# Cleanup of the Perceiver-layer kernel: unused names removed, long lines wrapped, and the tensor engine's waits around the weight-scale and coupling products restated

A Trainium2 kernel in raw Bass, reviewed for correctness before it was run.

## The reference

~~~python
import numpy as np
import jax
import jax.numpy as jnp
def _softmax(x, axis=-1):
    return jax.nn.softmax(x, axis=axis)
def _gelu(x):
    return jax.nn.gelu(x, approximate=True)
def _silu(x):
    return jax.nn.silu(x)
def _sigmoid(x):
    return jax.nn.sigmoid(x)
def _layernorm(x, axis=-1, eps=1e-05):
    m = jnp.mean(x, axis=axis, keepdims=True)
    v = jnp.var(x, axis=axis, keepdims=True)
    return (x - m) / jnp.sqrt(v + eps)
def _scatter_add(tgt, idx, src, axis=0):
    return tgt.at[idx].add(src)
def _segment_sum(src, seg, n):
    return jax.ops.segment_sum(src, seg, n)
kernel_name = 'mk_perceiver_d1_seqx_r2_0c1513'
def setup_inputs(seed: int=0):
    np.random.seed(seed)
    _w = jnp.asarray
    def _rec_inputs():
        import jax
        import jax.numpy as jnp
        _rk = jax.random.key(seed)
        x = 7.22e-05 + 1 * jax.random.normal(jax.random.fold_in(_rk, 1), (16, 64, 512), jnp.float32)
        _lenS = 64 - jax.random.randint(jax.random.fold_in(_rk, 7), (16,), 0, max(1, 64 // 4) + 1, jnp.int32)
        _lenS2 = 512 - jax.random.randint(jax.random.fold_in(_rk, 8), (16,), 0, max(1, 512 // 4) + 1, jnp.int32)
        _ctx_1024P = jax.random.normal(jax.random.fold_in(_rk, 11), (16, 16, 512), jnp.float32)
        _ctx_1024c = jax.random.dirichlet(jax.random.fold_in(_rk, 511), 0.3 * jnp.ones((16,), jnp.float32), (16, 512))
        _ctx_1024t = jnp.einsum('bsk,bkd->bsd', _ctx_1024c, _ctx_1024P)
        _ctx_1024t = _ctx_1024t * jax.lax.rsqrt(jnp.mean(jnp.square(_ctx_1024t)) + 1e-12) * 0.953939
        ctx_1024 = 2.81802e-05 + 1.00001 * (_ctx_1024t + 0.3 * jax.random.normal(jax.random.fold_in(_rk, 611), (16, 512, 512), jnp.float32))
        return (x, ctx_1024)
    x, ctx_1024 = _rec_inputs()
    def _L0_xattn_setup():
        import jax, jax.numpy as jnp
        import numpy as np
        B, T, S, D = (4, 1024, 2048, 512)
        TOP_K = 32
        def _read(query, mem_state, top_k, Wq, bq, Wk, bk, Wv, bv, Wo, bo):
            b, t, d = query.shape
            s = mem_state.shape[1]
            scale = 1.0 / np.sqrt(d)
            q = query @ Wq.T + bq
            k = mem_state @ Wk.T + bk
            v = mem_state @ Wv.T + bv
            scores = jnp.einsum('btd,bsd->bts', q, k) * scale
            if top_k < s:
                vals, idx = jax.lax.top_k(scores, top_k)
                b_ix = jnp.arange(b)[:, None, None]
                t_ix = jnp.arange(t)[None, :, None]
                masked = jnp.full_like(scores, -jnp.inf)
                scores = masked.at[b_ix, t_ix, idx].set(vals)
            attn = jax.nn.softmax(scores, axis=-1)
            ctx = jnp.einsum('bts,bsd->btd', attn, v)
            return ctx @ Wo.T + bo
        key = jax.random.key(seed)
        ks = jax.random.split(key, 12)
        std = 0.02
        inp = {'query': jax.random.normal(ks[0], (B, T, D), dtype=jnp.float32), 'mem_state': jax.random.normal(ks[1], (B, S, D), dtype=jnp.float32), 'top_k': TOP_K, 'Wq': jax.random.normal(ks[2], (D, D), dtype=jnp.float32) * std, 'bq': jnp.zeros((D,), dtype=jnp.float32), 'Wk': jax.random.normal(ks[3], (D, D), dtype=jnp.float32) * std, 'bk': jnp.zeros((D,), dtype=jnp.float32), 'Wv': jax.random.normal(ks[4], (D, D), dtype=jnp.float32) * std, 'bv': jnp.zeros((D,), dtype=jnp.float32), 'Wo': jax.random.normal(ks[5], (D, D), dtype=jnp.float32) * std, 'bo': jnp.zeros((D,), dtype=jnp.float32)}
        return inp
    _L0_xattn_all = _L0_xattn_setup()
    _L0_xattn_in = {k: v for k, v in _L0_xattn_all.items() if k in ('Wq', 'bq', 'Wk', 'bk', 'Wv', 'bv', 'Wo', 'bo')}
    del _L0_xattn_all
    def _L0_attn_setup():
        import jax, jax.numpy as jnp
        import numpy as np
        import math
        B, N, D, H, G = (4, 1024, 512, 16, 1024)
        HD = D // H
        MAX_SEQ = 1024
        STRIDE = (G - 1) / max(MAX_SEQ - 1, 1)
        def _forward(x, Wqkvg, bqkvg, wave_frequency, wave_damping, wave_phase, field_coupling, Wout, bout):
            b, n, d = x.shape
            qkvg = x @ Wqkvg.T + bqkvg
            q, k, v, gate_raw = jnp.split(qkvg, 4, axis=-1)
            to_heads = lambda t: t.reshape(b, n, H, HD).transpose(0, 2, 1, 3)
            q, k, v = (to_heads(q), to_heads(k), to_heads(v))
            seq_pos = jnp.arange(n, dtype=jnp.float32)
            field_pos = jnp.clip(seq_pos * STRIDE, 0.0, G - 2)
            idx_lo = jnp.clip(field_pos.astype(jnp.int32), 0, G - 2)
            idx_hi = idx_lo + 1
            frac = jnp.clip(field_pos - idx_lo.astype(jnp.float32), 0.0, 1.0)
            w_lo = (1.0 - frac)[None, None, :, None]
            w_hi = frac[None, None, :, None]
            q_feat = jax.nn.elu(q) + 1.0
            k_feat = jax.nn.elu(k) + 1.0
            deposit = k_feat * v
            field = jnp.zeros((b, H, G, HD), deposit.dtype)
            field = field.at[:, :, idx_lo, :].add(deposit * w_lo)
            field = field.at[:, :, idx_hi, :].add(deposit * w_hi)
            t = jnp.arange(G, dtype=jnp.float32)
            alpha = jax.nn.softplus(wave_damping)[:, None]
            omega = wave_frequency[:, None]
            phi = wave_phase[:, None]
            kernels = jnp.exp(-alpha * t[None, :]) * jnp.cos(omega * t[None, :] + phi)
            kernels = kernels / jnp.clip(jnp.sum(jnp.abs(kernels), axis=1, keepdims=True), 1e-08)
            kernel_fft = jnp.fft.rfft(kernels, n=2 * G, axis=-1)
            field_fft = jnp.fft.rfft(field, n=2 * G, axis=2)
            convolved = jnp.fft.irfft(field_fft * kernel_fft[None, :, :, None], n=2 * G, axis=2)[:, :, :G, :]
            coupling = jax.nn.softmax(field_coupling, axis=-1)
            field_c = jnp.einsum('ij,bjgd->bigd', coupling, convolved)
            gathered = field_c[:, :, idx_lo, :] * w_lo + field_c[:, :, idx_hi, :] * w_hi
            wave_output = q_feat * gathered
            gate = jax.nn.sigmoid(gate_raw).reshape(b, n, H, HD).transpose(0, 2, 1, 3)
            output = (wave_output * gate).transpose(0, 2, 1, 3).reshape(b, n, d)
            return output @ Wout.T + bout
        key = jax.random.key(seed)
        ks = jax.random.split(key, 5)
        x = jax.random.normal(ks[0], (B, N, D), jnp.float32)
        Wqkvg = jax.random.normal(ks[1], (4 * D, D), jnp.float32) * 0.02
        Wqkvg = Wqkvg.at[3 * D:].set(0.0)
        bqkvg = jnp.concatenate([jnp.zeros(3 * D, jnp.float32), jnp.full((D,), 2.0, jnp.float32)])
        wave_frequency = jnp.linspace(0.3, 4.0, H, dtype=jnp.float32)
        wave_damping = jnp.linspace(-3.0, 0.5, H, dtype=jnp.float32)
        wave_phase = jnp.linspace(0.0, math.pi, H, dtype=jnp.float32)
        field_coupling = jnp.eye(H, dtype=jnp.float32) + jax.random.normal(ks[2], (H, H), jnp.float32) * 0.01
        Wout = jax.random.normal(ks[3], (D, D), jnp.float32) * 0.02
        bout = jnp.zeros(D, jnp.float32)
        return dict(x=x, Wqkvg=Wqkvg, bqkvg=bqkvg, wave_frequency=wave_frequency, wave_damping=wave_damping, wave_phase=wave_phase, field_coupling=field_coupling, Wout=Wout, bout=bout)
    _L0_attn_all = _L0_attn_setup()
    _L0_attn_in = {k: v for k, v in _L0_attn_all.items() if k in ('Wqkvg', 'bqkvg', 'wave_frequency', 'wave_damping', 'wave_phase', 'field_coupling', 'Wout', 'bout')}
    del _L0_attn_all
    def _L0_ffn_setup():
        import jax, jax.numpy as jnp
        import numpy as np
        EMB = 512
        FF = 4 * EMB
        def _ternary(w):
            scale = jnp.maximum(jnp.mean(jnp.abs(w)), 1e-08)
            w_t = jnp.clip(jnp.round(w / scale), -1.0, 1.0)
            return w + jax.lax.stop_gradient(w_t - w)
        key = jax.random.key(seed)
        kx, k1, k2, kb1, kb2 = jax.random.split(key, 5)
        x = jax.random.normal(kx, (4, 1024, EMB), dtype=jnp.float32)
        lim1 = 1.0 / np.sqrt(EMB)
        lim2 = 1.0 / np.sqrt(FF)
        W1 = jax.random.uniform(k1, (FF, EMB), jnp.float32, -lim1, lim1)
        b1 = jax.random.uniform(kb1, (FF,), jnp.float32, -lim1, lim1)
        W2 = jax.random.uniform(k2, (EMB, FF), jnp.float32, -lim2, lim2)
        b2 = jax.random.uniform(kb2, (EMB,), jnp.float32, -lim2, lim2)
        return {'x': x, 'W1': W1, 'b1': b1, 'W2': W2, 'b2': b2}
    _L0_ffn_all = _L0_ffn_setup()
    _L0_ffn_in = {k: v for k, v in _L0_ffn_all.items() if k in ('W1', 'b1', 'W2', 'b2')}
    del _L0_ffn_all
    return {'x': x, 'ctx_1024': ctx_1024, 'L0_xattn_Wq': _L0_xattn_in['Wq'], 'L0_xattn_bq': _L0_xattn_in['bq'], 'L0_xattn_Wk': _L0_xattn_in['Wk'], 'L0_xattn_bk': _L0_xattn_in['bk'], 'L0_xattn_Wv': _L0_xattn_in['Wv'], 'L0_xattn_bv': _L0_xattn_in['bv'], 'L0_xattn_Wo': _L0_xattn_in['Wo'], 'L0_xattn_bo': _L0_xattn_in['bo'], 'L0_attn_Wqkvg': _L0_attn_in['Wqkvg'], 'L0_attn_bqkvg': _L0_attn_in['bqkvg'], 'L0_attn_wave_frequency': _L0_attn_in['wave_frequency'], 'L0_attn_wave_damping': _L0_attn_in['wave_damping'], 'L0_attn_wave_phase': _L0_attn_in['wave_phase'], 'L0_attn_field_coupling': _L0_attn_in['field_coupling'], 'L0_attn_Wout': _L0_attn_in['Wout'], 'L0_attn_bout': _L0_attn_in['bout'], 'L0_ffn_W1': _L0_ffn_in['W1'], 'L0_ffn_b1': _L0_ffn_in['b1'], 'L0_ffn_W2': _L0_ffn_in['W2'], 'L0_ffn_b2': _L0_ffn_in['b2']}
def reference(x, ctx_1024, L0_xattn_Wq, L0_xattn_bq, L0_xattn_Wk, L0_xattn_bk, L0_xattn_Wv, L0_xattn_bv, L0_xattn_Wo, L0_xattn_bo, L0_attn_Wqkvg, L0_attn_bqkvg, L0_attn_wave_frequency, L0_attn_wave_damping, L0_attn_wave_phase, L0_attn_field_coupling, L0_attn_Wout, L0_attn_bout, L0_ffn_W1, L0_ffn_b1, L0_ffn_W2, L0_ffn_b2):
    import jax
    import jax.numpy as jnp
    def _L0_xattn_ref(query, mem_state, top_k, Wq, bq, Wk, bk, Wv, bv, Wo, bo):
        import jax, jax.numpy as jnp
        import numpy as np
        B, T, S, D = (4, 1024, 2048, 512)
        TOP_K = 32
        def _read(query, mem_state, top_k, Wq, bq, Wk, bk, Wv, bv, Wo, bo):
            b, t, d = query.shape
            s = mem_state.shape[1]
            scale = 1.0 / np.sqrt(d)
            q = query @ Wq.T + bq
            k = mem_state @ Wk.T + bk
            v = mem_state @ Wv.T + bv
            scores = jnp.einsum('btd,bsd->bts', q, k) * scale
            if top_k < s:
                vals, idx = jax.lax.top_k(scores, top_k)
                b_ix = jnp.arange(b)[:, None, None]
                t_ix = jnp.arange(t)[None, :, None]
                masked = jnp.full_like(scores, -jnp.inf)
                scores = masked.at[b_ix, t_ix, idx].set(vals)
            attn = jax.nn.softmax(scores, axis=-1)
            ctx = jnp.einsum('bts,bsd->btd', attn, v)
            return ctx @ Wo.T + bo
        return _read(query, mem_state, top_k, Wq, bq, Wk, bk, Wv, bv, Wo, bo)
    def _L0_attn_ref(x, Wqkvg, bqkvg, wave_frequency, wave_damping, wave_phase, field_coupling, Wout, bout):
        import jax, jax.numpy as jnp
        import numpy as np
        import math
        B, N, D, H, G = (4, 1024, 512, 16, 1024)
        HD = D // H
        MAX_SEQ = 1024
        STRIDE = (G - 1) / max(MAX_SEQ - 1, 1)
        def _forward(x, Wqkvg, bqkvg, wave_frequency, wave_damping, wave_phase, field_coupling, Wout, bout):
            b, n, d = x.shape
            qkvg = x @ Wqkvg.T + bqkvg
            q, k, v, gate_raw = jnp.split(qkvg, 4, axis=-1)
            to_heads = lambda t: t.reshape(b, n, H, HD).transpose(0, 2, 1, 3)
            q, k, v = (to_heads(q), to_heads(k), to_heads(v))
            seq_pos = jnp.arange(n, dtype=jnp.float32)
            field_pos = jnp.clip(seq_pos * STRIDE, 0.0, G - 2)
            idx_lo = jnp.clip(field_pos.astype(jnp.int32), 0, G - 2)
            idx_hi = idx_lo + 1
            frac = jnp.clip(field_pos - idx_lo.astype(jnp.float32), 0.0, 1.0)
            w_lo = (1.0 - frac)[None, None, :, None]
            w_hi = frac[None, None, :, None]
            q_feat = jax.nn.elu(q) + 1.0
            k_feat = jax.nn.elu(k) + 1.0
            deposit = k_feat * v
            field = jnp.zeros((b, H, G, HD), deposit.dtype)
            field = field.at[:, :, idx_lo, :].add(deposit * w_lo)
            field = field.at[:, :, idx_hi, :].add(deposit * w_hi)
            t = jnp.arange(G, dtype=jnp.float32)
            alpha = jax.nn.softplus(wave_damping)[:, None]
            omega = wave_frequency[:, None]
            phi = wave_phase[:, None]
            kernels = jnp.exp(-alpha * t[None, :]) * jnp.cos(omega * t[None, :] + phi)
            kernels = kernels / jnp.clip(jnp.sum(jnp.abs(kernels), axis=1, keepdims=True), 1e-08)
            kernel_fft = jnp.fft.rfft(kernels, n=2 * G, axis=-1)
            field_fft = jnp.fft.rfft(field, n=2 * G, axis=2)
            convolved = jnp.fft.irfft(field_fft * kernel_fft[None, :, :, None], n=2 * G, axis=2)[:, :, :G, :]
            coupling = jax.nn.softmax(field_coupling, axis=-1)
            field_c = jnp.einsum('ij,bjgd->bigd', coupling, convolved)
            gathered = field_c[:, :, idx_lo, :] * w_lo + field_c[:, :, idx_hi, :] * w_hi
            wave_output = q_feat * gathered
            gate = jax.nn.sigmoid(gate_raw).reshape(b, n, H, HD).transpose(0, 2, 1, 3)
            output = (wave_output * gate).transpose(0, 2, 1, 3).reshape(b, n, d)
            return output @ Wout.T + bout
        return _forward(x, Wqkvg, bqkvg, wave_frequency, wave_damping, wave_phase, field_coupling, Wout, bout)
    def _L0_ffn_ref(x, W1, b1, W2, b2):
        import jax, jax.numpy as jnp
        import numpy as np
        EMB = 512
        FF = 4 * EMB
        def _ternary(w):
            scale = jnp.maximum(jnp.mean(jnp.abs(w)), 1e-08)
            w_t = jnp.clip(jnp.round(w / scale), -1.0, 1.0)
            return w + jax.lax.stop_gradient(w_t - w)
        h = jnp.einsum('bsd,fd->bsf', x, _ternary(W1)) + b1
        h = jax.nn.gelu(h, approximate=False)
        out = jnp.einsum('bsf,df->bsd', h, _ternary(W2)) + b2
        return out
    x = x + _L0_xattn_ref(_layernorm(x, axis=-1), ctx_1024, 32, L0_xattn_Wq, L0_xattn_bq, L0_xattn_Wk, L0_xattn_bk, L0_xattn_Wv, L0_xattn_bv, L0_xattn_Wo, L0_xattn_bo)
    x = x + _L0_attn_ref(_layernorm(x, axis=-1), L0_attn_Wqkvg, L0_attn_bqkvg, L0_attn_wave_frequency, L0_attn_wave_damping, L0_attn_wave_phase, L0_attn_field_coupling, L0_attn_Wout, L0_attn_bout)
    x = x + _L0_ffn_ref(_layernorm(x, axis=-1), L0_ffn_W1, L0_ffn_b1, L0_ffn_W2, L0_ffn_b2)
    return x
_drawn_inputs = setup_inputs
def setup_inputs(seed=0):
    import zlib
    import numpy as np
    out = dict(_drawn_inputs(seed))
    spreads = {'L0_xattn_bq': (0.0, 0.316),
     'L0_xattn_bk': (0.0, 2.0),
     'L0_xattn_bv': (0.0, 0.1),
     'L0_xattn_bo': (0.0, 0.1),
     'L0_attn_bout': (0.0, 0.1)}
    factors = {'L0_attn_bqkvg': 4.116,
     'L0_attn_wave_frequency': 3.682,
     'L0_attn_wave_damping': 3.894,
     'L0_attn_field_coupling': 6.928,
     'L0_ffn_b1': 52.281,
     'L0_ffn_b2': 64.0}
    for name, (base, spread) in spreads.items():
        noise = np.random.default_rng([zlib.crc32(name.encode()), seed]).standard_normal(out[name].shape)
        drawn = base * np.exp(spread * noise) if base else spread * noise
        out[name] = jnp.asarray(drawn.astype(out[name].dtype))
    for name, factor in factors.items():
        out[name] = (out[name] * factor).astype(out[name].dtype)
    return out
~~~

## The kernel before

This version passed the check below.

Parts that the change does not touch are left out, as marked.

~~~python
from contextlib import ExitStack
import concourse.bass as bass
from concourse import mybir
F32 = mybir.dt.float32
F32R = mybir.dt.float32r
I8 = mybir.dt.int8
ALU = mybir.AluOpType
ACT = mybir.ActivationFunctionType
AX = mybir.AxisListType
P = 128
B, T, D = 16, 64, 512
S = 512
SC = S // P
H = 16
HD = D // H
E8 = 8
G = 1024
FF = 2048
NT = B * T // P
DC = D // P
FC = FF // P
HALF = 512
EPS = 1e-5
SCALE = float(D) ** -0.5
KEEP = 32
GONE = -3.0e38
TWO_PI = 6.283185307179586
PI_HI = 6.28125
PI_MID = 0.0019350051879882812
PI_LO = TWO_PI - PI_HI - PI_MID
ROUND = 12582912.0
NC = G // P
CT = T + NC
def perceiver_kernel(nc, x, ctx, wq, wk, wv, woT, bo, wgT, bg, freq, damp, phase, coup, woutT, bout, w1T, w2T, b2,
                     small, out):
    st = ExitStack()
    with st:
        def sb(name, shape, dt=F32):
            return st.enter_context(nc.sbuf_tensor(name, shape, dt))
        def sem(name):
            return st.enter_context(nc.semaphore(name))
        def region(*layouts):
# ... lines 43 to 52 left out
            for layout in layouts:
# ... lines 54 to 56 left out
                with ExitStack() as short:
                    made.append([short.enter_context(nc.sbuf_tensor(*t)) for t in layout])
# ... lines 59 to 62 left out
        resid = sb("resid", [P, NT, D])
        xt_hi = sb("xt_hi", [P, DC, B * T], F32R)
        xt_lo = sb("xt_lo", [P, DC, B * T], F32R)
        (w1t, w2t), (xn6, bias_x, habs, cpr) = region(
            [("w1t", [P, DC, FF], I8), ("w2t", [P, FC, D], I8)],
            [("xn6", [P, NT - 2, D], F32), ("bias_x", [P, D], F32), ("habs", [P, H, NC], F32), ("cpr", [P, P], F32)])
        kern = sb("kern", [P, H, T])
        rnorm = sb("rnorm", [P, H])
        mix_hi = sb("mix_hi", [P, P], F32R)
        mix_lo = sb("mix_lo", [P, P], F32R)
        ident = sb("ident", [P, P])
        ones = sb("ones", [P, 1])
        mask8 = sb("mask8", [P, E8])
        fold = sb("fold", [P, T])
        xn = sb("xn", [P, 2, D])
        ln_s = sb("ln_s", [P, 3 * NT, 6])
        ln_mv = sb("ln_mv", [P, 3 * NT, 2])
        ln_ve = sb("ln_ve", [P, 3 * NT])
        ln_rs = sb("ln_rs", [P, 3 * NT])
        ln_nb = sb("ln_nb", [P, 3 * NT])
        neg_half = sb("neg_half", [P, 1])
        half_pi = sb("half_pi", [P, 1])
        b1c = sb("b1c", [P, FC])
        bqg = sb("bqg", [P, 2, DC])
        cols = sb("cols", [P, 3, DC])
        qbias = sb("qbias", [P, DC])
        bqbk = sb("bqbk", [P, 1])
        ctok = sb("ctok", [P, NT])
        mx8 = sb("mx8", [P, KEEP // 8, 8])
        nmax = sb("nmax", [P, 1])
        rsum = sb("rsum", [P, 1])
        rinv = sb("rinv", [P, NT])
        wabs = sb("wabs", [P, 8])
        wtot = sb("wtot", [P, 2])
        winv = sb("winv", [P, 4])
        (w1raw,), (ctxr,), (wgraw,), (qfT, conv) = region(
            [("w1raw", [P, DC, FF], F32)],
            [("ctxr", [P, 4, SC, D], F32)],
            [("wgraw", [P, 4, DC, D], F32)],
            [("qfT", [P, DC, B * T], F32), ("conv", [P, NT, D], F32)])
        (w2raw,), (nat_hi, nat_lo), (wk_hi, wk_lo, wv_hi, wv_lo), (toe_hi, toe_lo, woutraw, bias_o), \
            (wave_hi, wave_lo) = region(
            [("w2raw", [P, FC, D], F32)],
            [("nat_hi", [P, 2, SC, D], F32R), ("nat_lo", [P, 2, SC, D], F32R)],
            [("wk_hi", [P, DC, D], F32R), ("wk_lo", [P, DC, D], F32R),
             ("wv_hi", [P, DC, D], F32R), ("wv_lo", [P, DC, D], F32R)],
            [("toe_hi", [P, H, P], F32R), ("toe_lo", [P, H, P], F32R), ("woutraw", [P, DC, D], F32),
             ("bias_o", [P, D], F32)],
            [("wave_hi", [P, DC, B * T], F32R), ("wave_lo", [P, DC, B * T], F32R)])
        (m1_hi, m1_lo), (mt_hi, mt_lo), (wgq_hi, wgq_lo), (wout_hi, wout_lo) = region(
            [("m1_hi", [P, DC, D], F32R), ("m1_lo", [P, DC, D], F32R)],
            [("mt_hi", [P, 4, S], F32R), ("mt_lo", [P, 4, S], F32R)],
            [("wgq_hi", [P, DC, D], F32R), ("wgq_lo", [P, DC, D], F32R)],
            [("wout_hi", [P, DC, D], F32R), ("wout_lo", [P, DC, D], F32R)])
        (wqraw, wkraw), (qT,), (wgg_hi, wgg_lo) = region(
            [("wqraw", [P, DC, D], F32), ("wkraw", [P, DC, D], F32)],
            [("qT", [P, DC, B * T], F32)],
            [("wgg_hi", [P, DC, D], F32R), ("wgg_lo", [P, DC, D], F32R)])
        ((wvo_hi, wvo_lo, s_t, work, prob, at, amsb, amt_hi, amt_lo, qs),
         (targ, tdec, unread, _, wvraw, woraw, wpar, wtmp, cpl, tpos, unread8),
         (k_raw, v_raw),
         (dep_hi, dep_lo, bkb, bvb),
         (cvt_hi, cvt_lo, gate, bias_2, w1s, w2s, g32, g_hi, g_lo)) = region(
            [("wvo_hi", [P, DC, D], F32R), ("wvo_lo", [P, DC, D], F32R),
             ("s_t", [P, S], F32), ("work", [P, S], F32), ("prob", [P, S], F32), ("at", [P, 2, SC, P], F32R),
             ("amsb", [P, D], F32), ("amt_hi", [P, D], F32R), ("amt_lo", [P, D], F32R),
             ("qs", [P, DC, 2, P], F32R)],
            [("targ", [P, H, CT], F32), ("tdec", [P, H, CT], F32), ("unread", [P, D], F32),
             ("rest_below_wvo", [P, 2 * DC * D - 2 * H * CT - D], F32),
             ("wvraw", [P, DC, D], F32), ("woraw", [P, DC, D], F32), ("wpar", [P, 3, H], F32),
             ("wtmp", [P, 6, H], F32), ("cpl", [P, H], F32), ("tpos", [P, CT], F32), ("unread8", [P, FF], I8)],
            [("k_raw", [P, NT, D], F32), ("v_raw", [P, NT, D], F32)],
            [("dep_hi", [P, NT, D], F32R), ("dep_lo", [P, NT, D], F32R),
# ... lines 136 to 139 left out
        bank = [st.enter_context(nc.psum_tensor(f"bank{n}", [P, 512], F32)) for n in range(8)]
# ... lines 141 to 153 left out
        qbias_ps, qbias_ok, u_ps, bqbk_ok, ctok_sum, ctok_ok, xbias_ps, xbias_ok, xres_ok = map(sem, (
            "qbias_ps", "qbias_ok", "u_ps", "bqbk_ok", "ctok_sum", "ctok_ok", "xbias_ps", "xbias_ok", "xres_ok"))
        abs_ok, abssum_ps, scale_ok, w2_scaled, tern_ok = map(sem, (
            "abs_ok", "abssum_ps", "scale_ok", "w2_scaled", "tern_ok"))
        q_ps, q_ok = sem("q_ps"), sem("q_ok")
        sp_u, turns_ok, arg_ok, cos_ok, dec_ok, kern_ok, norm_ps, norm_ok, kern_cut = map(sem, (
            "sp_u", "turns_ok", "arg_ok", "cos_ok", "dec_ok", "kern_ok", "norm_ps", "norm_ok", "kern_cut"))
        cmax_ok, cexp_ok, cpr_ok, coup_ps, mix_ok = map(sem, ("cmax_ok", "cexp_ok", "cpr_ok", "coup_ps", "mix_ok"))
        ctx_turned, mt_hi_ok, mt_lo_ok, mt_used = map(sem, ("ctx_turned", "mt_hi_ok", "mt_lo_ok", "mt_used"))
        nat_hi_ok, nat_lo_ok, qs_ok, cross_ok, scores_ok = map(sem, (
# ... lines 164 to 187 left out
        def dep_view(buf, h):
            return buf[:, :, :].rearrange("p n (c h e) -> p n c h e", c=DC, h=H)[:, :, :, h, :]
        def token(t):
            return slice(t * P, t * P + P)
        def half(h):
# ... lines 193 to 207 left out
        def _(sp):
# ... lines 209 to 224 left out
            for b in range(B):
                if b < 4:
                    sp.wait_ge(tern_ok, b + 1)
                for h in range(2):
                    if b >= 4:
# ... lines 230 to 251 left out
        def _(pool):
            steps = [0]
            def link(ins):
                steps[0] += 1
                ins.then_inc(pool_step, 1)
                pool.wait_ge(pool_step, steps[0])
            link(pool.memset(ident[:, :], 0.0))
            pool.affine_select(out=ident[:, :], in_=ident[:, :], compare_op=ALU.not_equal, fill=1.0, base=0,
                               pattern=[[-1, P]], channel_multiplier=1).then_inc(consts, 1)
            pool.memset(neg_half[:, :], -0.5).then_inc(consts, 1)
            pool.memset(half_pi[:, :], TWO_PI / 4).then_inc(consts, 1)
            pool.memset(ones[:, :], 1.0).then_inc(consts, 1)
            pool.wait_ge(consts, 4)
            pool.tensor_tensor(fold[:, :], ident[:, 0:T], ident[:, T:P], ALU.add).then_inc(consts, 1)
            pool.wait_ge(consts, 5)
            for q in range(2):
                if q:
                    pool.wait_ge(tpos_ok, q)
                pool.iota(tpos[q * T:q * T + T, 0:T], pattern=[[1, T]], base=0, channel_multiplier=-1,
                          allow_small_or_imprecise_dtypes=True).then_inc(tpos_ok, 1)
            pool.wait_ge(tpos_ok, 2)
            pool.iota(tpos[:, T:CT], pattern=[[P, NC]], base=0, channel_multiplier=1,
                      allow_small_or_imprecise_dtypes=True).then_inc(tpos_ok, 1)
            def bc(row):
                return row.unsqueeze(2).to_broadcast([P, H, CT])
# ... lines 277 to 318 left out
            for i in range(NT + 4):
# ... lines 320 to 333 left out
                nat_lo_part(i - 1, 1)
            def split_lo(n, lo, raw, hi):
                pool.wait_ge(wg_hi_ok[n], 1)
                pool.tensor_tensor(lo, raw, f(hi), ALU.subtract).then_inc(wg_lo_ok[n], 1)
            split_lo(2, wgq_lo[:, :, :], wgraw[:, 2, :, :], wgq_hi[:, :, :])
            split_lo(3, wgg_lo[:, :, :], wgraw[:, 3, :, :], wgg_hi[:, :, :])
# ... lines 340 to 373 left out
                    pool.wait_ge(ln_ready, 2 * NT + t + 1)
                    pool.tensor_tensor(resid[:, t, :], resid[:, t, :], bias_2[:, :], ALU.add).then_inc(b2_ok, 1)
        @block.scalar
        def _(act):
            def ln_apply(n, t, to):
                act.wait_ge(ln_rstd, 2 * n + 2)
                act.activation(to, resid[:, t, :], ACT.Identity, bias=ln_nb[:, n:n + 1],
                               scale=ln_rs[:, n:n + 1]).then_inc(ln_ready, 1)
            def xt_part(n, t, src):
                act.wait_ge(xn_turned, n + 1)
                act.activation(xt_hi[:, :, token(t)], src[:, :].rearrange("p (c n) -> p c n", c=DC),
                               ACT.Copy).then_inc(xt_hi_ok, 1)
            act.wait_ge(sp_u, 1)
            act.activation(wtmp[:, 1, :], wtmp[:, 0, :], ACT.Exp, scale=-1.0).then_inc(sp_u, 1)
            act.wait_ge(cmax_ok, 1)
            act.activation(cpl[0:H, :], cpl[0:H, :], ACT.Exp, bias=nmax[0:H, :], scale=1.0,
                           accum_out=rsum[0:H, :]).then_inc(cexp_ok, 1)
            def m1_hi_part(e):
                act.wait_ge(m1_ps, e + 1)
                act.activation(m1_hi[:, e, :], bank[e][:, :], ACT.Copy).then_inc(m1_hi_ok, 1)
            def wvo_hi_part(d):
                act.wait_ge(wvo_ps, d + 1)
                act.activation(wvo_hi[:, d, :], bank[2 + d % 2][:, :], ACT.Copy).then_inc(wvo_hi_ok, 1)
            def abs_part(n, raw, w_in, k):
                act.wait_ge(w_in, 16)
                if n or k:
                    act.wait_ge(abs_ok, 4 * n + k)
                act.activation(unread8[:, :], raw[:, :, :].rearrange("p c n -> p (c n)")[:, k * FF:k * FF + FF], ACT.Abs,
                               accum_out=wabs[:, 4 * n + k:4 * n + k + 1]).then_inc(abs_ok, 1)
            def first_tiles(ts):
                for t in ts:
                    ln_apply(t, t, first_xn(t))
            def first_xt(ts):
                for t in ts:
                    xt_part(t, t, turn_bank(t))
            first_tiles((0, 1, 2, 3))
            m1_hi_part(0)
            m1_hi_part(1)
            first_tiles((4, 5))
            m1_hi_part(2)
            m1_hi_part(3)
            first_tiles((6, 7))
            first_xt(range(NT))
            for k in range(4):
                abs_part(0, w1raw, w1_in, k)
            act.wait_ge(arg_ok, 1)
            act.wait_ge(consts, 5)
            act.activation(targ[:, :, :], targ[:, :, :], ACT.Sin, bias=half_pi[:, :], scale=-1.0).then_inc(cos_ok, 1)
            act.wait_ge(dec_ok, 1)
            act.activation(tdec[:, :, :], tdec[:, :, :], ACT.Exp, scale=-1.0).then_inc(cos_ok, 1)
            act.wait_ge(qbias_ok, DC)
            for n in range(2 * DC):
                act.wait_ge(q_ps, n + 1)
                act.activation(qT[:, n // 2, half(n % 2)], q_bank(n)[:, :], ACT.Identity,
                               bias=qbias[:, n // 2:n // 2 + 1], scale=1.0).then_inc(q_ok, 1)
# ... lines 429 to 434 left out
                if n == 5:
                    act.wait_ge(scale_ok, 2)
                    for k in (2, 3):
                        v = w2raw[:, :, :].rearrange("p c n -> p (c n)")[:, k * FF:k * FF + FF]
                        act.activation(v, v, ACT.Copy, scale=winv[:, 3:4]).then_inc(w2_scaled, 1)
            for d in range(1, DC):
# ... lines 441 to 444 left out
            for i in range(NT + 4):
# ... lines 446 to 452 left out
                def am_part(pair, par):
                    if 0 <= pair < NT:
                        b = 2 * pair + par
                        act.wait_ge(am_ps, b + 1)
                        if b:
                            act.wait_ge(amt_ps, b)
                        act.activation(amsb[:, :], bank[4 + par][:, :], ACT.Copy).then_inc(am_ok, 1)
                def nat_hi_part(pair, par, cs):
                    if 0 <= pair < NT:
                        b = 2 * pair + par
                        if cs[0] == 0:
# ... lines 464 to 466 left out
                            else:
                                act.wait_ge(tern_ok, 8)
                        for c in cs:
                            act.activation(nat_hi[:, par, c, :], ctxr[:, b % 4, c, :], ACT.Copy).then_inc(nat_hi_ok, 1)
# ... lines 471 to 524 left out
                if i == NT + 1:
                    split_hi(1, wv_hi[:, :, :])
                cross(i, 0)
            act.wait_ge(mt_used, 4 * B)
# ... lines 529 to 568 left out
            for n in range(2 * DC + 1):
# ... lines 570 to 580 left out
                if n:
                    c, tokens = piece(n - 1)
                    act.wait_ge(wave_ok, n)
                    act.activation(wave_hi[:, c, tokens], qfT[:, c, tokens], ACT.Copy).then_inc(wave_hi_ok, 1)
                if n == 0:
                    act.wait_ge(wout_in, 16)
                    act.wait_ge(wq_ps, 2 * DC)
                    act.activation(wout_hi[:, :, :], woutraw[:, :, :], ACT.Copy).then_inc(wout_hi_ok, 1)
            ln3(0)
            ln3(1)
# ... lines 591 to 602 left out
        def _(dve):
# ... lines 604 to 618 left out
            def xt_lo_part(n, t, src):
                dve.wait_ge(xt_hi_ok, n + 1)
                dve.tensor_tensor(xt_lo[:, :, token(t)], src[:, :].rearrange("p (c n) -> p c n", c=DC),
                                  f(xt_hi[:, :, token(t)]), ALU.subtract).then_inc(xt_lo_ok, 1)
            dve.wait_ge(par_in, 64)
            dve.tensor_reduce(nmax[0:H, :], cpl[0:H, :], AX.X, ALU.max, negate=True).then_inc(cmax_ok, 1)
            d, u, z, z2, q, a = (wtmp[:, n, :] for n in range(6))
            absolute(d, wpar[:, 1, :]).then_inc(sp_u, 1)
# ... lines 627 to 639 left out
            link(dve.tensor_scalar(cpl[0:H, :], cpl[0:H, :], rinv[0:H, 0:1], None, ALU.mult))
            dve.tensor_copy(cpr[0:H, :].rearrange("p (h e) -> p h e", e=E8),
                            cpl[0:H, :].unsqueeze(2).to_broadcast([H, H, E8])).then_inc(cpr_ok, 1)
            dve.wait_ge(consts, 5)
            dve.tensor_reduce(mask8[:, :], ident[:, :].rearrange("p (h e) -> p e h", e=E8), AX.X,
                              ALU.add).then_inc(cpr_ok, 1)
            def m1_lo_part(e):
# ... lines 647 to 699 left out
            def scale_of(n, sums):
                dve.wait_ge(abssum_ps, n + 1)
                link(dve.tensor_scalar(winv[:, n:n + 1], sums, 1.0 / (FF * D), 1e-8, ALU.mult, ALU.max))
                dve.reciprocal(winv[:, n + 2:n + 3], winv[:, n:n + 1]).then_inc(scale_ok, 1)
                dve.wait_ge(scale_ok, n + 1)
            def wvo_lo_part(d):
                dve.wait_ge(wvo_hi_ok, d + 1)
                dve.tensor_tensor(wvo_lo[:, d, :], bank[2 + d % 2][:, :], f(wvo_hi[:, d, :]),
                                  ALU.subtract).then_inc(wvo_lo_ok, 1)
            def ternary(n, raw, to, k):
                v = raw[:, :, :].rearrange("p c n -> p (c n)")[:, k * FF:k * FF + FF]
                if n and k >= 2:
# ... lines 712 to 714 left out
                dve.tensor_scalar(to[:, :, :].rearrange("p c n -> p (c n)")[:, k * FF:k * FF + FF], v, 1.0, -1.0,
                                  ALU.min, ALU.max).then_inc(tern_ok, 1)
            dve.wait_ge(xn_turned, NT)
            scale_of(0, bank[3][:, 8:9])
            for k in range(4):
                ternary(0, w1raw, w1t, k)
                if k == 2:
                    scale_of(1, bank[5][:, 0:1])
                    wvo_lo_part(0)
                    dve.wait_ge(coup_ps, 1)
                    cview = bank[3][:, 16:16 + H].unsqueeze(2).to_broadcast([P, H, E8])
                    mview = mask8[:, :].unsqueeze(1).to_broadcast([P, H, E8])
                    link(dve.tensor_tensor(cpr[:, :].rearrange("p (h e) -> p h e", e=E8), cview, mview, ALU.mult))
                    link(dve.tensor_copy(mix_hi[:, :], cpr[:, :]))
                    dve.tensor_tensor(mix_lo[:, :], cpr[:, :], f(mix_hi[:, :]), ALU.subtract).then_inc(mix_ok, 1)
            dve.wait_ge(norm_ps, 1)
            link(dve.tensor_reduce(wtmp[:, 0, :], bank[4][:, 0:P].rearrange("p (h c) -> p h c", h=H), AX.X, ALU.add))
# ... lines 732 to 739 left out
            dve.wait_ge(ctok_ok, 1)
            def split_lo(n, lo, raw, hi):
                dve.wait_ge(wg_hi_ok[n], 1)
                dve.tensor_tensor(lo, raw, f(hi), ALU.subtract).then_inc(wg_lo_ok[n], 1)
            for i in range(NT + 4):
                def mt_lo_part(j):
# ... lines 746 to 777 left out
                if i == NT + 2:
                    split_lo(1, wv_lo[:, :, :], wgraw[:, 1, :, :], wv_hi[:, :, :])
                sum_rows(i - 1, 1)
                mt_lo_part(2)
# ... lines 782 to 868 left out
            def wave_rest(n):
                c, tokens = piece(n)
                dve.wait_ge(wout_lo_ok, 1)
                dve.wait_ge(wave_hi_ok, n + 1)
                dve.tensor_tensor(wave_lo[:, c, tokens], qfT[:, c, tokens], f(wave_hi[:, c, tokens]),
                                  ALU.subtract).then_inc(wave_lo_ok, 1)
            def add_wave(t):
# ... lines 876 to 881 left out
            for n in range(2 * DC + 2):
# ... lines 883 to 892 left out
                if n == 1:
                    dve.wait_ge(wout_hi_ok, 1)
                    dve.tensor_tensor(wout_lo[:, :, :], woutraw[:, :, :], f(wout_hi[:, :, :]),
                                      ALU.subtract).then_inc(wout_lo_ok, 1)
            for t in range(3, NT):
# ... lines 898 to 919 left out
        def _(pe):
            def three(to, w_hi, w_lo, x_hi, x_lo, first, last):
                pe.matmul(to, w_hi, x_lo, start=first, stop=False)
                pe.matmul(to, w_lo, x_hi, start=False, stop=False)
                return pe.matmul(to, w_hi, x_hi, start=False, stop=last)
            def turn(to, tile):
                for c in range(DC):
                    ins = pe.transpose(to[:, token(c)], tile[:, token(c)], ident[:, :])
                return ins
            for o in range(DC):
                pe.wait_ge(wqk_in[o], 32)
                for e in range(DC):
                    ins = pe.matmul(bank[e][:, :], wqraw[:, o, token(e)], wkraw[:, o, :], start=(o == 0),
                                    stop=(o == DC - 1))
                    if o == DC - 1:
                        ins.then_inc(m1_ps, 1)
            def turn_first(t):
# ... lines 937 to 941 left out
                turn(turn_bank(t), first_xn(t)).then_inc(xn_turned, 1)
            def vector(to, col, raw):
                for o in range(DC):
                    ins = pe.matmul(to, cols[:, col, o:o + 1].to_broadcast([P, P]), raw(o), start=(o == 0),
                                    stop=(o == DC - 1))
                return ins
# ... lines 948 to 959 left out
            def wvo_product(d):
                for v in range(DC):
                    ins = pe.matmul(bank[2 + d % 2][:, :], wvraw[:, v, token(d)], woraw[:, v, :], start=(v == 0),
                                    stop=(v == DC - 1))
                ins.then_inc(wvo_ps, 1)
# ... lines 965 to 968 left out
            vector(bank[4][:, :], 2, lambda o: woraw[:, o, :]).then_inc(xbias_ps, 1)
            def total(to, n):
                pe.wait_ge(abs_ok, 4 * n + 4)
                for k in range(4 * n, 4 * n + 4):
                    ins = pe.matmul(to, wabs[:, k:k + 1].to_broadcast([P, P]), ones[:, :], start=(k == 4 * n),
                                    stop=(k == 4 * n + 3))
                ins.then_inc(abssum_ps, 1)
            pe.wait_ge(m1_lo_ok, DC)
            pe.wait_ge(xt_lo_ok, NT)
            for n in range(2 * DC):
                d, h = n // 2, n % 2
                if n >= 4:
                    pe.wait_ge(q_ok, n - 3)
                for e in range(DC):
                    ins = three(q_bank(n)[:, :], m1_hi[:, e, token(d)], m1_lo[:, e, token(d)],
                                xt_hi[:, e, half(h)], xt_lo[:, e, half(h)], e == 0, e == DC - 1)
                ins.then_inc(q_ps, 1)
                if n == 0:
                    pe.wait_ge(bqbk_ok, 1)
                    total(bank[3][:, 8:9], 0)
                if n == 3:
                    pe.wait_ge(kern_ok, 3)
                    pe.wait_ge(xbias_ok, 1)
                    pe.matmul(bank[4][:, 0:P], ones[:, :].to_broadcast([P, P]),
                              habs[:, :, :].rearrange("p h c -> p (h c)"), start=True, stop=True).then_inc(norm_ps, 1)
                if n == 4:
                    pe.wait_ge(cpr_ok, 2)
                    pe.wait_ge(tern_ok, 1)
                    pe.matmul(bank[3][:, 16:16 + H], cpr[0:H, :], ident[0:H, 0:H], start=True, stop=True).then_inc(coup_ps, 1)
                if n == 5:
                    pe.wait_ge(ctok_sum, NT)
                    total(bank[5][:, 0:1], 1)
            pe.wait_ge(mix_ok, 1)
            for d in range(1, DC):
                if d >= 2:
                    pe.wait_ge(wvo_lo_ok, d - 1)
                wvo_product(d)
            pe.wait_ge(tern_ok, 5)
            pe.wait_ge(q_ok, 2 * DC)
            def k_product(t):
                pe.wait_ge(wg_lo_ok[0], 1)
                pe.wait_ge(xt_lo_ok, NT + t + 1)
                if t == 0:
                    pe.wait_ge(scores_ok, 2 * NT)
                if t >= 2:
                    pe.wait_ge(kb_ok, t - 1)
                for d in range(DC):
                    ins = three(bank[2 * (t % 2)][:, :], xt_hi[:, d, token(t)], xt_lo[:, d, token(t)], wk_hi[:, d, :],
                                wk_lo[:, d, :], d == 0, d == DC - 1)
                ins.then_inc(k_ps, 1)
            def v_product(t):
                pe.wait_ge(wg_lo_ok[1], 1)
                if t >= 2:
                    pe.wait_ge(vb_ok, t - 1)
                for d in range(DC):
                    ins = three(bank[2 * (t % 2) + 1][:, :], xt_hi[:, d, token(t)], xt_lo[:, d, token(t)], wv_hi[:, d, :],
                                wv_lo[:, d, :], d == 0, d == DC - 1)
                ins.then_inc(v_ps, 1)
            for i in range(NT + 4):
                def chunk(j):
                    if i < NT:
                        b, d, g = 2 * i + j // DC, j % DC, 2 * DC * i + j
                        if d == 0:
                            pe.wait_ge(ctx_in[b % 4], 32 * (b // 4 + 1))
                        early = g < 4 * DC + 2
                        if g >= 4:
                            pe.wait_ge(mt_lo_ok, g - 3 if early else g - 1)
                        for c in range(SC):
                            ins = pe.transpose(ctx_bank(g)[:, token(c)], ctxr[:, b % 4, c, token(d)], ident[:, :])
                        ins.then_inc(ctx_turned, 1)
                def score(g):
                    if 0 <= g < 2 * DC * NT:
                        pair, par, d = g // (2 * DC), g // DC % 2, g % DC
                        pe.wait_ge(mt_lo_ok, g + 1)
                        if d == 0:
                            pe.wait_ge(qs_ok, 4 * pair + 2 * par + 2)
                            if pair:
                                pe.wait_ge(scores_ok, 2 * pair - 1 + par)
                        pe.matmul(bank[2 + par][:, :], qs[:, d, par, :], mt_lo[:, g % 4, :], start=(d == 0), stop=False)
                        pe.matmul(bank[2 + par][:, :], qs[:, d, par, :], mt_hi[:, g % 4, :], start=False,
                                  stop=(d == DC - 1)).then_inc(mt_used, 1)
                def weigh(pair, par, part):
                    if 0 <= pair < NT:
                        b = 2 * pair + par
                        if part == 0:
                            pe.wait_ge(at_lo_ok, pair + 1)
                            if b >= 2:
                                pe.wait_ge(am_ok, b - 1)
                        pe.wait_ge(nat_lo_ok, SC * b + 2 * part + 2)
                        for c in (2 * part, 2 * part + 1):
                            pe.matmul(bank[4 + par][:, :], at[:, par, c, :], nat_lo[:, par, c, :], start=(c == 0),
                                      stop=False)
                            ins = pe.matmul(bank[4 + par][:, :], at[:, par, c, :], nat_hi[:, par, c, :], start=False,
                                            stop=(c == SC - 1))
                        if part:
                            ins.then_inc(am_ps, 1)
                def join(pair, par):
                    if 0 <= pair < NT:
                        b = 2 * pair + par
                        pe.wait_ge(am_ok, b + 1)
                        if par == 0 and pair:
                            pe.wait_ge(amt_lo_ok, pair)
                        for d in range(DC):
                            at0 = d * P + T * par
                            ins = pe.matmul(bank[7][:, at0:at0 + T], amsb[:, token(d)], fold[:, :], start=True, stop=True)
                        ins.then_inc(amt_ps, 1)
                def project(pair, steps):
                    if 0 <= pair < NT:
                        if steps[0] == 0:
                            pe.wait_ge(amt_lo_ok, pair + 1)
                            if pair:
                                pe.wait_ge(x1_ok, pair)
                        for d in steps:
                            ins = three(bank[6][:, :], amt_hi[:, token(d)], amt_lo[:, token(d)], wvo_hi[:, d, :],
                                        wvo_lo[:, d, :], d == 0, d == DC - 1)
                        if steps[-1] == DC - 1:
                            ins.then_inc(att_ps, 1)
                def turn_prob(pair):
                    if 0 <= pair < NT:
                        pe.wait_ge(kept_ok, pair + 1)
                        if pair >= 1:
                            pe.wait_ge(am_ok, 2 * pair - 1)
                        if pair >= 3:
                            pe.wait_ge(xt_lo_ok, NT + pair - 2)
                        turn(bank[4], prob).then_inc(prob_turned, 1)
                g0 = 2 * DC * i
                ahead = 3 if i < 2 else 2
                if i >= NT + 2:
                    k_product(i - NT - 2)
                if i == NT + 3:
                    v_product(0)
                chunk(0)
# ... lines 1101 to 1144 left out
            def features(to, hi, lo, n):
                c, tokens = piece(n)
                for d in range(DC):
                    ins = three(to, hi[:, d, token(c)], lo[:, d, token(c)], xt_hi[:, d, tokens], xt_lo[:, d, tokens],
                                d == 0, d == DC - 1)
                return ins
            for n in range(2 * DC):
                if n >= 4:
                    pe.wait_ge(qact_ok, 2 * n - 6)
                features(bank[4 + n % 4][:, :], wgq_hi, wgq_lo, n).then_inc(wq_ps, 1)
            pe.wait_ge(dep_lo_ok, NT)
            pe.wait_ge(toe_zero, 4)
            pe.wait_ge(toe_lo_ok, 2)
            for h in range(H):
                if h >= 4:
                    pe.wait_ge(conv_odd_ok if h % 2 else conv_ok, h // 2 - 1)
                to = bank[h % 4][:, 0:NT * HD].rearrange("p (n c e) -> p n c e", n=NT, c=DC)
                three(to, toe_hi[:, h, :], toe_lo[:, h, :], dep_view(dep_hi, h), dep_view(dep_lo, h), True,
                      True).then_inc(conv_ps, 1)
            def wave_out(t):
                if t == 0:
                    pe.wait_ge(wout_lo_ok, 1)
                    pe.wait_ge(qact_ok, 4 * DC)
                if t % 4 == 0:
                    pe.wait_ge(wave_lo_ok, DC * (t // 4 + 1))
                if t >= 2:
                    pe.wait_ge(x2_ok, t - 1)
                for c in range(DC):
                    ins = three(bank[4 + t % 2][:, :], wave_hi[:, c, token(t)], wave_lo[:, c, token(t)], wout_hi[:, c, :],
                                wout_lo[:, c, :], c == 0, c == DC - 1)
                ins.then_inc(out_ps, 1)
            def turn3(t):
                pe.wait_ge(ln_ready, 2 * NT + t + 1)
                if t >= 2:
                    pe.wait_ge(xt_lo_ok, 2 * NT + t - 1)
                else:
                    pe.wait_ge(wave_ok, 2 * DC)
                turn(bank[2 + t % 2], xn[:, t % 2, :]).then_inc(xn_turned, 1)
            pe.wait_ge(wg_lo_ok[3], 1)
            pe.wait_ge(qact_ok, 4 * DC)
            for n in range(2 * DC + 1):
                if n < 2 * DC:
                    c, h = n % DC, n // DC
                    if n >= 2:
                        pe.wait_ge(gate_ok, n - 1)
                    features(bank[6 + n % 2][:, :], wgg_hi, wgg_lo, n).then_inc(wg_ps, 1)
                    if n == 0:
                        pe.wait_ge(conv_ok, H // 2)
                        pe.wait_ge(conv_odd_ok, H // 2)
                    if n >= 2:
                        pe.wait_ge(cvt_lo_ok, n - 1)
                    for k in range(4):
                        ins = pe.transpose(bank[n % 2][:, token(k)], conv[:, 4 * h + k, token(c)], ident[:, :])
                    ins.then_inc(conv_turned, 1)
                if n:
                    m = n - 1
                    pe.wait_ge(cvt_lo_ok, m + 1)
                    if m >= 2:
                        pe.wait_ge(wave_ok, m - 1)
                    three(bank[2 + m % 2][:, :], mix_hi[:, :], mix_lo[:, :], cvt_hi[:, m % 2, :], cvt_lo[:, m % 2, :],
                          True, True).then_inc(mixed, 1)
                if n >= DC + 2:
                    wave_out(n - DC - 2)
# ... lines 1208 to 1211 left out
            def down(n):
# ... lines 1213 to 1218 left out
                for k in range(4):
# ... lines 1220 to 1222 left out
                    to = bank[down_bank(t)][:, :]
                    pe.matmul(to, g_lo[:, n % 2, token(k)], w2s[:, n % 2, :], start=(c == 0), stop=False)
                    ins = pe.matmul(to, g_hi[:, n % 2, token(k)], w2s[:, n % 2, :], start=False, stop=(c == FC - 1))
                    if n == 2 * FC - 1:
                        ins.then_inc(last_down, 1)
                    elif k == 3:
                        ins.then_inc(down_used, 1)
            for n in range(2 * FC + 1):
                if n < 2 * FC:
# ... lines 1232 to 1235 left out
                    for d in range(DC):
                        pe.matmul(bank[n % 2][:, :], w1s[:, n % 2, d, :], xt_lo[:, d, half(n // FC)], start=(d == 0),
                                  stop=False)
                        ins = pe.matmul(bank[n % 2][:, :], w1s[:, n % 2, d, :], xt_hi[:, d, half(n // FC)],
                                        start=False, stop=(d == DC - 1))
                    ins.then_inc(up_ps, 1)
# ... lines 1242 to 1245 left out
def kernel(x, ctx_1024, L0_xattn_Wq, L0_xattn_bq, L0_xattn_Wk, L0_xattn_bk, L0_xattn_Wv, L0_xattn_bv, L0_xattn_Wo,
           L0_xattn_bo, L0_attn_Wqkvg, L0_attn_bqkvg, L0_attn_wave_frequency, L0_attn_wave_damping,
           L0_attn_wave_phase, L0_attn_field_coupling, L0_attn_Wout, L0_attn_bout, L0_ffn_W1, L0_ffn_b1, L0_ffn_W2,
           L0_ffn_b2):
    import numpy as np
    import concourse.bacc as bacc
    from concourse.bass_utils import run_bass_kernel_spmd
    a = np.asarray
    def by_chunk(v, n):
# ... lines 1255 to 1275 left out
    for name, v in arrays.items():
        arrays[name] = v = np.ascontiguousarray(v)
        ins[name] = nc.dram_tensor(name, v.shape, mybir.dt.from_np(v.dtype), kind="ExternalInput").ap()
    out = nc.dram_tensor("out", (B, T, D), F32, kind="ExternalOutput").ap()
# ... lines 1280 to 1284 left out
~~~

## The change

The change removes an unused import and an unused SBUF tensor, and wraps some long lines without altering their operands. It also restates two tensor-engine waits. They used to watch `tern_ok`, the count of finished ternary weight quarters. They now watch `scale_ok`, which is raised once the absolute-sum totals have left PSUM and is the event the tensor engine actually needs before it reuses those banks.

~~~diff
--- before.py
+++ after.py
@@ -1,6 +1,5 @@
 from contextlib import ExitStack
-import concourse.bass as bass
 from concourse import mybir
 F32 = mybir.dt.float32
 F32R = mybir.dt.float32r
 I8 = mybir.dt.int8
@@ -92,9 +91,8 @@
         nmax = sb("nmax", [P, 1])
         rsum = sb("rsum", [P, 1])
         rinv = sb("rinv", [P, NT])
         wabs = sb("wabs", [P, 8])
-        wtot = sb("wtot", [P, 2])
         winv = sb("winv", [P, 4])
         (w1raw,), (ctxr,), (wgraw,), (qfT, conv) = region(
             [("w1raw", [P, DC, FF], F32)],
             [("ctxr", [P, 4, SC, D], F32)],
@@ -397,9 +395,10 @@
             def abs_part(n, raw, w_in, k):
                 act.wait_ge(w_in, 16)
                 if n or k:
                     act.wait_ge(abs_ok, 4 * n + k)
-                act.activation(unread8[:, :], raw[:, :, :].rearrange("p c n -> p (c n)")[:, k * FF:k * FF + FF], ACT.Abs,
+                quarter = raw[:, :, :].rearrange("p c n -> p (c n)")[:, k * FF:k * FF + FF]
+                act.activation(unread8[:, :], quarter, ACT.Abs,
                                accum_out=wabs[:, 4 * n + k:4 * n + k + 1]).then_inc(abs_ok, 1)
             def first_tiles(ts):
                 for t in ts:
                     ln_apply(t, t, first_xn(t))
@@ -992,19 +991,20 @@
                     pe.matmul(bank[4][:, 0:P], ones[:, :].to_broadcast([P, P]),
                               habs[:, :, :].rearrange("p h c -> p (h c)"), start=True, stop=True).then_inc(norm_ps, 1)
                 if n == 4:
                     pe.wait_ge(cpr_ok, 2)
-                    pe.wait_ge(tern_ok, 1)
-                    pe.matmul(bank[3][:, 16:16 + H], cpr[0:H, :], ident[0:H, 0:H], start=True, stop=True).then_inc(coup_ps, 1)
+                    pe.wait_ge(scale_ok, 1)
+                    pe.matmul(bank[3][:, 16:16 + H], cpr[0:H, :], ident[0:H, 0:H], start=True,
+                              stop=True).then_inc(coup_ps, 1)
                 if n == 5:
                     pe.wait_ge(ctok_sum, NT)
                     total(bank[5][:, 0:1], 1)
             pe.wait_ge(mix_ok, 1)
             for d in range(1, DC):
                 if d >= 2:
                     pe.wait_ge(wvo_lo_ok, d - 1)
                 wvo_product(d)
-            pe.wait_ge(tern_ok, 5)
+            pe.wait_ge(scale_ok, 2)
             pe.wait_ge(q_ok, 2 * DC)
             def k_product(t):
                 pe.wait_ge(wg_lo_ok[0], 1)
                 pe.wait_ge(xt_lo_ok, NT + t + 1)
@@ -1020,10 +1020,10 @@
                 pe.wait_ge(wg_lo_ok[1], 1)
                 if t >= 2:
                     pe.wait_ge(vb_ok, t - 1)
                 for d in range(DC):
-                    ins = three(bank[2 * (t % 2) + 1][:, :], xt_hi[:, d, token(t)], xt_lo[:, d, token(t)], wv_hi[:, d, :],
-                                wv_lo[:, d, :], d == 0, d == DC - 1)
+                    ins = three(bank[2 * (t % 2) + 1][:, :], xt_hi[:, d, token(t)], xt_lo[:, d, token(t)],
+                                wv_hi[:, d, :], wv_lo[:, d, :], d == 0, d == DC - 1)
                 ins.then_inc(v_ps, 1)
             for i in range(NT + 4):
                 def chunk(j):
                     if i < NT:
@@ -1069,9 +1069,10 @@
                         if par == 0 and pair:
                             pe.wait_ge(amt_lo_ok, pair)
                         for d in range(DC):
                             at0 = d * P + T * par
-                            ins = pe.matmul(bank[7][:, at0:at0 + T], amsb[:, token(d)], fold[:, :], start=True, stop=True)
+                            ins = pe.matmul(bank[7][:, at0:at0 + T], amsb[:, token(d)], fold[:, :], start=True,
+                                            stop=True)
                         ins.then_inc(amt_ps, 1)
                 def project(pair, steps):
                     if 0 <= pair < NT:
                         if steps[0] == 0:
@@ -1169,10 +1170,10 @@
                     pe.wait_ge(wave_lo_ok, DC * (t // 4 + 1))
                 if t >= 2:
                     pe.wait_ge(x2_ok, t - 1)
                 for c in range(DC):
-                    ins = three(bank[4 + t % 2][:, :], wave_hi[:, c, token(t)], wave_lo[:, c, token(t)], wout_hi[:, c, :],
-                                wout_lo[:, c, :], c == 0, c == DC - 1)
+                    ins = three(bank[4 + t % 2][:, :], wave_hi[:, c, token(t)], wave_lo[:, c, token(t)],
+                                wout_hi[:, c, :], wout_lo[:, c, :], c == 0, c == DC - 1)
                 ins.then_inc(out_ps, 1)
             def turn3(t):
                 pe.wait_ge(ln_ready, 2 * NT + t + 1)
                 if t >= 2:
~~~

## The check

The check is the build for the chip, then a run in the instruction-level simulator with its race detector on. The run must end, and the outputs must be finite and agree with the reference within bounds. The ways it can end:

A. it passes
B. a data race: two accesses to the same memory (SBUF, PSUM or DRAM) that nothing orders, a PSUM bank conflict among them
C. a semaphore race: a wait that different increments can meet, or an increment or clear that is not ordered with a wait and can change what the wait sees
D. deadlock or hang: instructions wait on each other for ever, whether the build finds the cycle, the simulator stops, or the run times out
E. NaN or inf turns up in an output or on the way
F. wrong values: finite, but they differ from the reference by more than the check allows
G. a read of memory that was never written or still holds another tile's data, or an access out of bounds
H. the build refuses the kernel: no space, an operand or instruction that the hardware rules do not allow, or a check of the builder such as low-precision accumulation
I. the chip stops the program with an error

## The review, before the run

The only behavioural edits are two PE waits, one removed SBUF tensor and one removed import. The rest is line wrapping with the same operands. In `abs_part`, `quarter` is the same slice as before.

**Who raises `scale_ok`.** Only DVE raises it, in `scale_of(n, ...)`. That function waits on `abssum_ps`, runs a linked `tensor_scalar` that reads the PSUM total, then issues the `reciprocal` carrying `.then_inc(scale_ok, 1)`. The link makes DVE wait for the PSUM read before the reciprocal. So `scale_ok >= 1` means bank 3 column 8 has been read, and `scale_ok >= 2` means bank 5 column 0 has been read. It is raised exactly twice, in order, by one engine. ACT already waits for 2, so the count is reachable.

**First wait, n == 4, bank 3.**
- PE writes `bank[3][:, 16:16 + H]` with `start=True`. By the Trainium skill's PSUM page, the whole bank × quadrant counts for a collision, so DVE's read of column 8 must be finished first.
- `scale_ok >= 1` gives exactly that. The remainder of `tern_ok >= 1` was the first `ternary` call, on a quarter of `w1raw` and `w1t`, which this matmul does not touch.
- The earlier `bqbk` use of bank 3 is covered at n == 0 by `bqbk_ok`.
- `cpr` is covered by `cpr_ok >= 2`, and DVE rewrites it only after `coup_ps`.
- DVE's next read of bank 3 is `cview`, after `coup_ps`. PE's next write there is `wvo_product(1)`, after `mix_ok`.

**Second wait, before the context loop.** This place deserves the least trust. `tern_ok >= 5` came after everything DVE did before the first `w2` quarter. That includes the norm reduction, which reads `bank[4][:, 0:P]` after `scale_of(1)`. `scale_ok >= 2` alone does not cover bank 4. The early context ring has four banks, and `ctx_bank` is not shown, so bank 4 could be among them.

- Chunks g = 0..3 are written before any `mt_lo_ok` wait. From g = 4 the wait is `g - 3` while `early` holds and `g - 1` after that, at least 1, and that increment comes from DVE's main loop, after all of this.
- PE also passes `pe.wait_ge(wvo_lo_ok, d - 1)` with d = 3, so it has seen `wvo_lo_ok >= 2`.
- The `k` loop calls only `wvo_lo_part(0)`, and the norm `tensor_reduce` follows that loop directly. `wvo_lo_part(1)` must therefore come after that linked reduction in DVE's order.
- Hence PE is ordered behind the bank 4 read, whatever banks the ring uses.
- Bank 5 is covered by `scale_ok >= 2`.
- The q ring must avoid banks 2 to 5, which are in use during the q loop. That leaves 0, 1, 6 and 7, all released by `q_ok >= 2 * DC`.
- Scores reuse banks 2 and 3 only after `mt_lo_ok`, which follows the remaining `wvo_lo_part` reads.

**SBUF ordering once carried through PE.** Shared regions were checked for reliance on the old wait.
- `ctxr` over `w1raw`: SP waits `tern_ok, b + 1` itself, and one slot is 4·512 = 2048 floats, the same as one quarter.
- `nat_hi` over `w2raw`: ACT waits `tern_ok, 8` itself.
- `qs` (floats 8192 to 9216) lies over `wtmp` (8240 to 8336), which the norm reduction writes. The `wvo_lo_ok` chain, passed on by `wvo_product(3)` and `wvo_ps`, still puts ACT behind that reduction. The writer of `qs` is not shown, so this is slightly less certain.
- `habs` and `cpr` under `w2t`: DVE has waited `norm_ps` and `coup_ps`.

**Deadlock.** Each new wait is met earlier in DVE's program than the old one: `scale_ok` 1 precedes `tern_ok` 1, and `scale_ok` 2 is raised inside the `k == 2` step, before `tern_ok` 4. `scale_of(1)` needs `total(bank[5], 1)` at n == 5, which PE reaches without needing `scale_ok` 2. No cycle is added.

**Removed names.** No visible line uses `bass.` or `wtot`. Scales go from PSUM straight to `winv`, and the builder comes from `concourse.bacc`. A use in omitted code would stop the build, which is a small residual risk. Losing the 8-byte `wtot` only shifts later allocations.

**Numerics and uninitialised reads.** No operand, order of sums or dtype changes, and nothing newly read lacks a writer.

Chances: A 91%, B 4%, C 1%, D 0.5%, E 0.3%, F 0.7%, G 0.5%, H 1.7%, I 0.3%.

Forecast: A.

## The result

The version passed the check.

## Which parts matter

Each of these was run through the same check:

- the change without its part at lines 401 to 997 (from `act.activation(unread8[:, :], raw[:, :, :].rearrange("p c n -> p (c n)`) of the kernel before: passed the check
- the change without its part at lines 1006 to 1006 (from `pe.wait_ge(tern_ok, 5)`) of the kernel before: passed the check
- the change without its part at lines 1073 to 1174 (from `ins = pe.matmul(bank[7][:, at0:at0 + T], amsb[:, token(d)], fold[:, :]`) of the kernel before: passed the check

## Why

The change keeps the orderings that the old waits gave and that the later code shown uses, and the race check found nothing unordered in the rest. For the bank 4 read, that ordering comes from a line the change does not touch.

**Coupling product in bank 3 (n == 4).** `total(bank[3][:, 8:9], 0)` writes column 8 and raises `abssum_ps`. DVE reads it in `scale_of(0, bank[3][:, 8:9])`, and the linked `tensor_scalar` is the only reader of that total shown. The `reciprocal` behind it raises `scale_ok`. `pe.wait_ge(scale_ok, 1)` therefore says that the read is over before PE writes `bank[3][:, 16:16 + H]`.

The columns differ, but the Trainium skill's page "PSUM — Partial Sum Buffer" counts a conflict by bank and quadrant, so an order is needed. The old `tern_ok` 1 added only the first `ternary` call, on a quarter of `w1raw` and `w1t`, which this product does not touch. The run without the part at lines 401 to 997 kept the old wait and also passed.

Three slips here, none of them run:
- Waiting on `abssum_ps` would prove nothing, because PE's own matmul raises it and not DVE's read.
- Dropping the wait would leave `cpr_ok` as the only wait in that `if` block. DVE raises that before it reaches `scale_of(0)`.
- Waiting for `scale_ok` 2 would hang. PE would stand at n == 4. DVE would stand in `scale_of(1)` at `k == 2`, waiting for `abssum_ps` 2. That increment comes from `total(bank[5][:, 0:1], 1)` at n == 5, later in PE's order.

**Entry to the context loop.** The old `tern_ok` 5 is replaced by `scale_ok` 2. By program order the new wait is already met when PE reaches it. PE has passed `pe.wait_ge(mix_ok, 1)`. DVE raises `mix_ok` in the `k == 2` step after `scale_of(1, ...)`, which itself ends in `dve.wait_ge(scale_ok, n + 1)` with n = 1. So DVE's read of bank 5 is ordered before the loop by `mix_ok` as well. Removing the new wait altogether was not run. The run that kept `tern_ok` 5 passed, so the old and new waits are both enough.

**The norm read of bank 4.** DVE's `link(dve.tensor_reduce(wtmp[:, 0, :], bank[4][:, 0:P]...` comes after the `k` loop, so neither `scale_ok` 2 nor `mix_ok` covers it. What does is `pe.wait_ge(wvo_lo_ok, d - 1)` at d = 3, which asks for 2.

The first increment is `wvo_lo_part(0)`, inside the `k` loop. The function is defined just above the loop, and no other call is shown before the norm reduction. The second increment therefore comes later in DVE's order. PE enters the context loop behind that read, whichever banks the ring uses.

Weakening that wait to ask for only 1 would remove this proof (not run). It would also leave nothing shown that holds `wvo_product(3)`, which writes bank 3, until `wvo_lo_part(1)` has read that bank, whatever `ctx_bank` is.

**Shared SBUF.** The direct consumers of `tern_ok` that are shown still wait on it themselves: SP with `sp.wait_ge(tern_ok, b + 1)` before it loads `ctxr` over `w1raw`, and ACT with `act.wait_ge(tern_ok, 8)` on the `nat_hi` path over `w2raw`.

**Names.** The unused import and `wtot` are gone in the changed version and in the three part runs, and all four built and passed.

**Not settled.** No run removes or weakens a wait beyond what the change does, so the runs do not show which of the remaining waits are necessary. The writer of `qs`, which overlays `wtmp`, is in omitted lines, so its order rests on the clean race check. Nothing shows whether the earlier release saves time.

## On a chip

No chip run is shown. The PSUM page says that two engines in one bank and quadrant at once raise an error, that colliding reads mostly get wrong data and that colliding ScalarE or VectorE writes are mostly dropped, so the orders traced above also have to hold there. They rest on semaphores in the code and not on timing, but whether the earlier release makes the kernel faster rests on nothing shown.

## The review in hindsight

The forecast was right. The deciding step was to ask what else `tern_ok >= 5` had carried besides the scale read. The review found the norm read of bank 4, stated that "`scale_ok >= 2` alone does not cover bank 4", and closed it with `pe.wait_ge(wvo_lo_ok, d - 1)` at d = 3. That argument does not need the hidden `ctx_bank`.

Its line "Bank 5 is covered by `scale_ok >= 2`" is right, but it does not add that `pe.wait_ge(mix_ok, 1)` a few lines above already implies that wait, since DVE raises `mix_ok` after passing its own wait for `scale_ok` 2. Seeing that would have shown the second new wait to be redundant. The question would then have been simply whether `tern_ok` 5 could be deleted.

## What to carry to other kernels

When a wait is moved to an earlier event of the same engine, list everything that engine does, and every wait it passes, between the new event and the old one, and look for another wait that covers each item a later access depends on. Check which waits the waiting engine has already passed, because the new wait may add nothing and the real order may rest on a line outside the change. For a count, confirm that the increment that reaches it does not need work that stands later in the waiter's own program.
